# First full version: two-pass split-precision graph kernel with hand-placed semaphores across all five engine streams

A Trainium2 kernel in raw Bass, reviewed for correctness before it was run.

## The reference

~~~python
import numpy as np
import jax
import jax.numpy as jnp
def _softmax(x, axis=-1):
    return jax.nn.softmax(x, axis=axis)
def _gelu(x):
    return jax.nn.gelu(x, approximate=True)
def _silu(x):
    return jax.nn.silu(x)
def _sigmoid(x):
    return jax.nn.sigmoid(x)
def _layernorm(x, axis=-1, eps=1e-05):
    m = jnp.mean(x, axis=axis, keepdims=True)
    v = jnp.var(x, axis=axis, keepdims=True)
    return (x - m) / jnp.sqrt(v + eps)
def _scatter_add(tgt, idx, src, axis=0):
    return tgt.at[idx].add(src)
def _segment_sum(src, seg, n):
    return jax.ops.segment_sum(src, seg, n)
kernel_name = 'mk_adj_resnorm_d2_adj_r2_f09700'
def setup_inputs(seed: int=0):
    np.random.seed(seed)
    _w = jnp.asarray
    def _rec_inputs():
        import jax
        import jax.numpy as jnp
        _gk = jax.random.key(seed)
        x = -0.0005207 + 1.001 * jax.random.normal(jax.random.fold_in(_gk, 1), (4096, 128), jnp.float32)
        _a = jax.random.bernoulli(jax.random.fold_in(_gk, 2), 0.000976562, (4096, 4096))
        _a = jnp.logical_or(_a, jnp.eye(4096, dtype=bool))
        _af = _a.astype(jnp.float32)
        _af = _af * jax.random.uniform(jax.random.fold_in(_gk, 3), (4096, 4096), jnp.float32, 0.05, 1)
        adj = _af
        return (x, adj)
    x, adj = _rec_inputs()
    def _L0_gnn_setup():
        import jax, jax.numpy as jnp
        import numpy as np
        N = 4096
        D = 128
        L = 3
        def _cxin_conv(x, a, eps, W, b):
            ax = a @ x
            h = ax + (1.0 + eps[0]) * ax
            for i in range(L):
                h = jax.nn.relu(h @ W[i].T + b[i])
            return h
        key = jax.random.key(seed)
        ks = jax.random.split(key, 8)
        s = 1.0 / np.sqrt(D)
        return {'x1': jax.random.normal(ks[0], (N, D), jnp.float32), 'x2': jax.random.normal(ks[1], (N, D), jnp.float32), 'G1': jax.random.uniform(ks[2], (N, N), jnp.float32), 'G2': jax.random.uniform(ks[3], (N, N), jnp.float32), 'eps1': jnp.zeros((1,), jnp.float32), 'eps2': jnp.zeros((1,), jnp.float32), 'W1': jax.random.normal(ks[4], (L, D, D), jnp.float32) * s, 'b1': jnp.zeros((L, D), jnp.float32), 'W2': jax.random.normal(ks[5], (L, D, D), jnp.float32) * s, 'b2': jnp.zeros((L, D), jnp.float32), 'Wm': jax.random.normal(ks[6], (D, 2 * D), jnp.float32) * (1.0 / np.sqrt(2 * D)), 'bm': jnp.zeros((D,), jnp.float32)}
    _L0_gnn_all = _L0_gnn_setup()
    _L0_gnn_in = {k: v for k, v in _L0_gnn_all.items() if k in ('x2', 'eps1', 'eps2', 'W1', 'b1', 'W2', 'b2', 'Wm', 'bm')}
    del _L0_gnn_all
    def _L1_gnn_setup():
        import jax, jax.numpy as jnp
        import numpy as np
        key = jax.random.key(seed)
        k1, k2, k3, k4 = jax.random.split(key, 4)
        N, F_in, F_out = (4096, 128, 128)
        x = jax.random.normal(k1, (N, F_in), dtype=jnp.float32)
        adj = jax.random.uniform(k2, (N, N), dtype=jnp.float32)
        lim = 1.0 / np.sqrt(F_in)
        W = jax.random.uniform(k3, (F_out, F_in), dtype=jnp.float32, minval=-lim, maxval=lim)
        b = jax.random.uniform(k4, (F_out,), dtype=jnp.float32, minval=-lim, maxval=lim)
        return {'x': x, 'adj': adj, 'W': W, 'b': b}
    _L1_gnn_all = _L1_gnn_setup()
    _L1_gnn_in = {k: v for k, v in _L1_gnn_all.items() if k in ('W', 'b')}
    del _L1_gnn_all
    return {'x': x, 'adj': adj, 'L0_gnn_x2': _L0_gnn_in['x2'], 'L0_gnn_eps1': _L0_gnn_in['eps1'], 'L0_gnn_eps2': _L0_gnn_in['eps2'], 'L0_gnn_W1': _L0_gnn_in['W1'], 'L0_gnn_b1': _L0_gnn_in['b1'], 'L0_gnn_W2': _L0_gnn_in['W2'], 'L0_gnn_b2': _L0_gnn_in['b2'], 'L0_gnn_Wm': _L0_gnn_in['Wm'], 'L0_gnn_bm': _L0_gnn_in['bm'], 'L1_gnn_W': _L1_gnn_in['W'], 'L1_gnn_b': _L1_gnn_in['b']}
def reference(x, adj, L0_gnn_x2, L0_gnn_eps1, L0_gnn_eps2, L0_gnn_W1, L0_gnn_b1, L0_gnn_W2, L0_gnn_b2, L0_gnn_Wm, L0_gnn_bm, L1_gnn_W, L1_gnn_b):
    import jax
    import jax.numpy as jnp
    def _L0_gnn_ref(x1, x2, G1, G2, eps1, eps2, W1, b1, W2, b2, Wm, bm):
        import jax, jax.numpy as jnp
        import numpy as np
        N = 4096
        D = 128
        L = 3
        def _cxin_conv(x, a, eps, W, b):
            ax = a @ x
            h = ax + (1.0 + eps[0]) * ax
            for i in range(L):
                h = jax.nn.relu(h @ W[i].T + b[i])
            return h
        out1 = _cxin_conv(x1, G1, eps1, W1, b1)
        out2 = _cxin_conv(x2, G2, eps2, W2, b2)
        merged = jnp.concatenate((out1, out2), axis=1)
        return merged @ Wm.T + bm
    def _L1_gnn_ref(x, adj, W, b):
        import jax, jax.numpy as jnp
        import numpy as np
        N = adj.shape[0]
        adj = adj + jnp.eye(N, dtype=adj.dtype)
        deg = adj.sum(axis=1)
        deg_inv_sqrt = deg ** (-0.5)
        deg_inv_sqrt = jnp.where(jnp.isinf(deg_inv_sqrt), 0.0, deg_inv_sqrt)
        adj_normalized = deg_inv_sqrt[:, None] * adj * deg_inv_sqrt[None, :]
        support = x @ W.T + b
        return adj_normalized @ support
    x = _layernorm(x + _L0_gnn_ref(x, L0_gnn_x2, adj, adj, L0_gnn_eps1, L0_gnn_eps2, L0_gnn_W1, L0_gnn_b1, L0_gnn_W2, L0_gnn_b2, L0_gnn_Wm, L0_gnn_bm), axis=-1)
    x = _layernorm(x + _L1_gnn_ref(x, adj, L1_gnn_W, L1_gnn_b), axis=-1)
    return x
_drawn_inputs = setup_inputs
def setup_inputs(seed=0):
    import zlib
    import numpy as np
    out = dict(_drawn_inputs(seed))
    spreads = {'L0_gnn_b1': (0.0, 0.1), 'L0_gnn_b2': (0.0, 0.1), 'L0_gnn_bm': (0.0, 0.1)}
    factors = {}
    for name, (base, spread) in spreads.items():
        noise = np.random.default_rng([zlib.crc32(name.encode()), seed]).standard_normal(out[name].shape)
        drawn = base * np.exp(spread * noise) if base else spread * noise
        out[name] = jnp.asarray(drawn.astype(out[name].dtype))
    for name, factor in factors.items():
        out[name] = (out[name] * factor).astype(out[name].dtype)
    return out
~~~

## The kernel

A first version; none has passed the check yet.

The kernel streams the adjacency matrix twice. The first pass computes both aggregations, the row degrees, the three-layer MLPs, the merge and the first layernorm; the second multiplies the adjacency by the scaled support and applies the second layernorm. Each 32x32-transposed tile, except those of kind `F` in the second pass, is split into a rounded float32r high part (ScalarE) and a low part (GpSimd or VectorE), so that TensorE can use fast float32r products at near-fp32 accuracy. Chunk epilogues are spread over the next chunk's tiles, staging reuses idle buffers, and the freed `x` operand space becomes extra slots for the second pass.

~~~python
from contextlib import ExitStack
import concourse.bass as bass
from concourse import mybir
F32 = mybir.dt.float32
F32R = mybir.dt.float32r
ALU = mybir.AluOpType
ACT = mybir.ActivationFunctionType
AX = mybir.AxisListType
P = 128
LN_EPS = 1e-5
LAYERS = 3
ORDER = [(0, q) for q in range(6)] + [(1, q) for q in range(6)] + [(0, 6), (0, 7), (1, 6), (1, 7)]
KIND = ["P", "F", "P", "D", "P", "F", "P", "P"]
KINDS = [KIND[q] for _, q in ORDER]
PLAIN = [q for q in range(8) if KIND[q] == "F"]
UNITS = [ORDER[p] for p in range(0, len(ORDER), 2)]
def program(nc, x, adj, x2, eps1, eps2, W1, b1, W2, b2, Wm, bm, W, b, out, y_dram):
    N, D = x.shape
    G = 16
    CH = N // (32 * G)
    TB = 4
    UN = CH // 2
    UC = N // UN // 4
    QS = range(CH)
    PAIRS = CH // 2
    TILES = CH * CH
    assert D == P and UC == 256
    A_v = adj.rearrange("(u g h i) (v a k) -> u h v a i g k", u=UN, g=G, h=2, i=32, v=UN, a=4)
    x_stage = [t.rearrange("(v a t j) d -> v a j t d", v=UN, a=4, t=8, j=32) for t in (x, x2)]
    y_v = y_dram.rearrange("(u a b h j) d -> u h a j b d", u=UN, a=4, b=TB, h=2, j=32)
    out_v = out.rearrange("(u a b h j) d -> u h a j b d", u=UN, a=4, b=TB, h=2, j=32)
    with ExitStack() as ctx:
        def sb(name, shape, dt=F32, c=ctx):
            return c.enter_context(nc.sbuf_tensor(name, shape, dt))
        def sem(name):
            return ctx.enter_context(nc.semaphore(name))
        Sh = sb("S_hi", [P, CH, TB, D], F32R)
        Sl = sb("S_lo", [P, CH, TB, D], F32R)
        S32 = sb("S_plain", [P, 2, TB, D])
        hid = sb("hidden", [P, 2, TB * P])
        WT = sb("weights_T", [P, 9, P])
        ident = sb("ident", [P, P])
        quad_sum = sb("quad_sum", [P, P])
        bm_row = sb("bm_row", [P, D])
        b_row = sb("b_row", [P, D])
        vecs = sb("vecs", [2 * LAYERS, P])
        bT = sb("bias_T", [P, 2 * LAYERS])
        ax_scale = sb("ax_scale", [P, 2])
        deg_part = sb("deg_part", [P, UN, G])
        deg_quad = sb("deg_quad", [P, G])
        deg = sb("deg", [P, TB])
        deg_zero = sb("deg_zero", [P, TB])
        deg_pow = sb("deg_pow", [P, TB])
        dinv = sb("dinv", [P, TB])
        dinv_all = sb("dinv_all", [P, CH, TB])
        stats = sb("stats", [P, TB, 6])
        moments = sb("moments", [P, TB, 2])
        var_eps = sb("var_eps", [P, TB])
        rstd = sb("rstd", [P, TB])
        minus_half = sb("minus_half", [P, TB])
        R = sb("A_rows", [P, 2, G, UC])
        T = sb("A_cols", [P, 4, TB, G, 32])
        H = sb("A_hi", [P, 2, TB, G * 32], F32R)
        L = sb("A_lo", [P, 2, TB, G * 32], F32R)
        with ExitStack() as first:
            Xh1 = sb("x_hi", [P, CH, TB, D], F32R, first)
            Xl1 = sb("x_lo", [P, CH, TB, D], F32R, first)
            Xh2 = sb("x2_hi", [P, CH, TB, D], F32R, first)
            Xl2 = sb("x2_lo", [P, CH, TB, D], F32R, first)
        Xh, Xl = (Xh1, Xh2), (Xl1, Xl2)
        H2 = sb("A_hi_2", [P, TB, G * 32], F32R)
        y_in = sb("y_in", [P, 2, TB, D])
        sb("keep_x_hi", [P, 2, TB, D])
        L2 = sb("A_lo_2", [P, TB, G * 32], F32R)
        z_out = sb("z_out", [P, 2, TB, D])
        sb("keep_x_lo", [P, 2, TB, D])
        R2 = sb("A_rows_2", [P, 2, G, UC])
        R_slot = [R[:, 0], R[:, 1], R2[:, 0], R2[:, 1]]
        H_slot = [H[:, 0], H[:, 1], H2[:]]
        L_slot = [L[:, 0], L[:, 1], L2[:]]
        bank = [ctx.enter_context(nc.psum_tensor(f"bank{i}", [P, 512], F32)) for i in range(6)]
        acc, hidp, V, U = bank[0:2], bank[2:4], bank[4], bank[5]
        rows_in = [sem(f"rows_in{i}") for i in range(4)]
        x_in = [sem(f"x_in{v}") for v in range(UN)]
        weights_in = sem("weights_in")
        consts_in = sem("consts_in")
        xh_done, xl_done = sem("xh_done"), sem("xl_done")
        masks = sem("masks")
        scale_ready = sem("scale_ready")
        wt_done, wt_ready = sem("wt_done"), sem("wt_ready")
        t_done, deg_half = sem("t_done"), sem("deg_half")
        h_done = sem("h_done")
        pool_l, dve_l = sem("pool_l"), sem("dve_l")
        h_used, l_used, t_used = sem("h_used"), sem("l_used"), sem("t_used")
        acc1_done = sem("acc1_done")
        hid_ready, hid_done = sem("hid_ready"), sem("hid_done")
        deg_cols, deg_summed = sem("deg_cols"), sem("deg_summed")
        merged = sem("merged")
        norm_step, pow_done, y_done = sem("norm_step"), sem("pow_done"), sem("y_done")
        yt_done, yt_ready, support = sem("yt_done"), sem("yt_ready"), sem("support")
        s_step, sh_done, sl_done, yp_done = sem("s_step"), sem("sh_done"), sem("sl_done"), sem("yp_done")
        y_stored, plain_ready = sem("y_stored"), sem("plain_ready")
        prod_ready, prod_t = sem("prod_ready"), sem("prod_t")
        y_back = [sem(f"y_back{i}") for i in range(2)]
        norm2_step, pow2_done, out_ready = sem("norm2_step"), sem("pow2_done"), sem("out_ready")
        stored = [sem(f"stored{i}") for i in range(2)]
        NORM, SSTEP, NORM2 = 10, 2, 4
        x_stage_buf = [hid[:].rearrange("p t (s d) -> p (t s) d", d=D),
                       S32[:].rearrange("p t s d -> p (t s) d")]
        t3 = T[:, 3].rearrange("p t g i -> p (t g i)").rearrange("p (t s d) -> p t s d", t=2, d=D)
        stage = [x_stage_buf, [t3[:, 0], t3[:, 1]], x_stage_buf, x_stage_buf]
        w_stage = hid[:].rearrange("p t (s d) -> p (t s) d", d=D)
        w_last = S32[:, 0, 0, :]
        def before(p, kinds):
            return sum(KINDS[i] in kinds for i in range(p))
        NSPLIT, NPOOL, NDVE, NPLAIN = (before(16, k) for k in ("PD", "P", "D", "F"))
        def split_no(r, p):
            return NSPLIT * r + before(p, "PD")
        def low_made(eng, r, p):
            if KINDS[p] == "P":
                eng.wait_ge(pool_l, TILES + NPOOL * r + before(p, "P") + 1)
            else:
                eng.wait_ge(dve_l, NDVE * r + before(p, "D") + 1)
        def slot_free(eng, r, p, used):
            s = before(p, "PD")
            if isinstance(r, int) and r == 0 and s < 3:
                if s < 2:
                    eng.wait_ge(used, TILES - 1 + s)
                else:
                    eng.wait_ge(l_used, TILES)
            else:
                eng.wait_ge(used, TILES + split_no(r, p) - 2)
        block = ctx.enter_context(nc.Block())
        @block.sync
        def _(sp):
            def load_rows(slot, u, h, v):
                for a in range(4):
                    sp.dma_start(R_slot[slot][32 * a:32 * a + 32], A_v[u, h, v, a]).then_inc(rows_in[slot], 16)
            def load_x(v):
                for t in range(2):
                    for a in range(4):
                        sp.dma_start(stage[v][t][32 * a:32 * a + 32], x_stage[t][v, a]).then_inc(x_in[v], 16)
            def load_weights():
                for t, w in enumerate((W1, W2)):
                    sp.dma_start(w_stage[:, 3 * t:3 * t + 3, :], w.rearrange("l e d -> e l d")).then_inc(weights_in, 16)
                sp.dma_start(w_stage[:, 6:8, :], Wm.rearrange("e (s d) -> e s d", s=2)).then_inc(weights_in, 16)
                sp.dma_start(w_last, W).then_inc(weights_in, 16)
            load_x(0)
            load_rows(0, 0, 0, 0)
            load_x(1)
            sp.wait_ge(xl_done, 2)
            load_x(2)
            load_rows(1, 0, 0, 1)
            sp.wait_ge(deg_half, 2)
            load_rows(0, 0, 0, 2)
            sp.wait_ge(xl_done, 6)
            load_x(3)
            sp.wait_ge(deg_half, 4)
            load_rows(1, 0, 0, 3)
            sp.wait_ge(xl_done, 8)
            load_weights()
            def chunk_rows(c, u, h):
                for v in range(UN):
                    sp.wait_ge(deg_half, 8 * c + 2 * v - 2)
                    load_rows(v % 2, u, h, v)
            chunk_rows(1, 0, 1)
            with sp.Fori(1, UN) as u:
                for h in range(2):
                    chunk_rows(2 * u + h, u, h)
            def pair_rows(r):
                for n, (par, q) in enumerate(UNITS):
                    if isinstance(r, int) and n < 2:
                        sp.wait_ge(deg_half, TILES - 2 + 2 * n)
                    elif isinstance(r, int) and n < 4:
                        sp.wait_ge(l_used, TILES)
                    else:
                        sp.wait_ge(t_done, TILES + 16 * r + 2 * (n - 4) + 2)
                    load_rows(n % 4, r, par, q // 2)
            pair_rows(0)
            with sp.Fori(1, PAIRS) as r:
                pair_rows(r)
        @block.gpsimd
        def _(pool):
            nc.gpsimd.memset(ident[:], 0.0).then_inc(masks, 1)
            nc.gpsimd.memset(quad_sum[:], 0.0).then_inc(masks, 1)
            nc.gpsimd.memset(minus_half[:], -0.5).then_inc(masks, 1)
            pool.wait_ge(masks, 2)
            nc.gpsimd.affine_select(out=ident[:], in_=ident[:], compare_op=ALU.not_equal, fill=1.0, base=0,
                                    pattern=[[-1, P]], channel_multiplier=1).then_inc(masks, 1)
            for s in range(-3, 4):
                nc.gpsimd.affine_select(out=quad_sum[:], in_=quad_sum[:], compare_op=ALU.not_equal, fill=1.0,
                                        base=32 * s, pattern=[[-1, P]], channel_multiplier=1).then_inc(masks, 1)
                pool.wait_ge(masks, 8 + s)
            def low(dst, t, hi):
                return nc.gpsimd.tensor_tensor(dst.rearrange("p t n -> p (t n)"),
                                               t.rearrange("p t g i -> p (t g i)"),
                                               hi.rearrange("p t n -> p (t n)").bitcast(F32), ALU.subtract)
            def powers(pc):
                pool.wait_ge(norm_step, NORM * pc + 9)
                nc.gpsimd.tensor_tensor(rstd[:], var_eps[:], minus_half[:], ALU.pow).then_inc(pow_done, 1)
                nc.gpsimd.tensor_tensor(deg_pow[:], deg[:], minus_half[:], ALU.pow).then_inc(pow_done, 1)
            def chunk_low(c):
                start = isinstance(c, int) and c == 0
                for q in QS:
                    n = CH * c + q
                    pool.wait_ge(h_done, n + 1)
                    if not (start and q < 2):
                        pool.wait_ge(l_used, n - 1)
                    low(L[:, q % 2], T[:, q % 4], H[:, q % 2]).then_inc(pool_l, 1)
                    if q == 5 and not start:
                        powers(c - 1)
            chunk_low(0)
            with pool.Fori(1, CH) as c:
                chunk_low(c)
            def powers2(k):
                pool.wait_ge(norm2_step, NORM2 * k + NORM2)
                nc.gpsimd.tensor_tensor(rstd[:], var_eps[:], minus_half[:], ALU.pow).then_inc(pow2_done, 1)
            def pair_low(r):
                start = isinstance(r, int)
                for p, kind in enumerate(KINDS):
                    if kind == "P":
                        s = before(p, "PD") % 3
                        pool.wait_ge(h_done, TILES + split_no(r, p) + 1)
                        slot_free(pool, r, p, l_used)
                        low(L_slot[s], T[:, p % 4], H_slot[s]).then_inc(pool_l, 1)
                    if start and p == 6:
                        powers(CH - 1)
                    if not start and p == 4:
                        powers2(2 * r - 2)
                    if not start and p == 8:
                        powers2(2 * r - 1)
            pair_low(0)
            with pool.Fori(1, PAIRS) as r:
                pair_low(r)
            powers2(CH - 2)
            powers2(CH - 1)
        @block.scalar
        def _(act):
            nc_act = nc.scalar
            act.dma_start(bm_row[:], bm.rearrange("(o d) -> o d", o=1).to_broadcast([P, D])).then_inc(consts_in, 16)
            act.dma_start(b_row[:], b.rearrange("(o d) -> o d", o=1).to_broadcast([P, D])).then_inc(consts_in, 16)
            for t, (e, bias) in enumerate(((eps1, b1), (eps2, b2))):
                act.dma_start(ax_scale[:, t:t + 1], e.rearrange("(o d) -> o d", o=1).to_broadcast([P, 1])).then_inc(consts_in, 16)
                act.dma_start(vecs[LAYERS * t:LAYERS * t + LAYERS, :], bias).then_inc(consts_in, 16)
            def x_high(v):
                act.wait_ge(x_in[v], 128)
                for t in range(2):
                    dst = Xh[t][:, 2 * v:2 * v + 2].rearrange("p h b d -> p b h d")
                    nc_act.activation(dst, stage[v][t].rearrange("p (b h) d -> p b h d", h=2), ACT.Copy).then_inc(xh_done, 1)
            def high(dst, t):
                return nc_act.activation(dst.rearrange("p t n -> p (t n)"), t.rearrange("p t g i -> p (t g i)"), ACT.Copy)
            def take_ax(pc, t):
                if t == 0:
                    act.wait_ge(acc1_done, pc + 1)
                    if not (isinstance(pc, int) and pc == 0):
                        act.wait_ge(merged, pc)
                    else:
                        act.wait_ge(scale_ready, 1)
                        act.wait_ge(wt_done, 1)
                else:
                    act.wait_ge(l_used, CH * pc + CH)
                nc_act.activation(hid[:, t], acc[t][:], ACT.Copy, scale=ax_scale[:, t:t + 1]).then_inc(hid_ready, 1)
            def relu(pc, layer):
                for t in range(2):
                    act.wait_ge(hid_done, 2 * LAYERS * pc + 2 * layer + t + 1)
                    dst, src = hid[:, t], hidp[t][:]
                    if layer == LAYERS - 1:
                        dst = dst.rearrange("p (b a i) -> p a b i", a=4, b=TB)
                        src = src.rearrange("p (a b i) -> p a b i", a=4, b=TB)
                    i = LAYERS * t + layer
                    nc_act.activation(dst, src, ACT.Relu, bias=bT[:, i:i + 1]).then_inc(hid_ready, 1)
            def take_yt(pc, dst):
                act.wait_ge(yt_done, pc + 1)
                if not (isinstance(pc, int) and pc == 0):
                    act.wait_ge(support, pc)
                nc_act.activation(dst, U[:], ACT.Copy).then_inc(yt_ready, 1)
            def s_high(pc):
                act.wait_ge(s_step, SSTEP * pc + 2)
                nc_act.activation(Sh[:, pc], V[:].rearrange("p (b d) -> p b d", b=TB), ACT.Copy).then_inc(sh_done, 1)
            def store_y(pc, u, h, src):
                act.wait_ge(yp_done, pc + 1)
                for a in range(4):
                    act.dma_start(y_v[u, h, a], src[32 * a:32 * a + 32]).then_inc(y_stored, 16)
            def chunk_high(c, u=None, h=None):
                first = isinstance(c, int) and c == 0
                second = isinstance(c, int) and c == 1
                for q in QS:
                    n = CH * c + q
                    if first and q % 2 == 0:
                        x_high(q // 2)
                    act.wait_ge(t_done, n + 1)
                    if not (first and q < 2):
                        act.wait_ge(h_used, n - 1)
                    high(H[:, q % 2], T[:, q % 4]).then_inc(h_done, 1)
                    if first:
                        if q == 5:
                            act.wait_ge(wt_done, 1)
                            nc_act.activation(WT[:, 0:4].rearrange("p s d -> p (s d)"), hidp[0][:], ACT.Copy).then_inc(wt_ready, 1)
                            nc_act.activation(WT[:, 4:8].rearrange("p s d -> p (s d)"), hidp[1][:], ACT.Copy).then_inc(wt_ready, 1)
                            nc_act.activation(WT[:, 8], V[:, 0:P], ACT.Copy).then_inc(wt_ready, 1)
                            nc_act.activation(bT[:], V[:, P:P + 2 * LAYERS], ACT.Copy).then_inc(wt_ready, 1)
                            act.wait_ge(wt_ready, 4)
                        continue
                    pc = c - 1
                    if q == 0:
                        take_ax(pc, 0)
                        take_ax(pc, 1)
                    if q == 1:
                        relu(pc, 0)
                    if q == 2:
                        relu(pc, 1)
                        if not second:
                            s_high(pc - 1)
                    if q == 3:
                        relu(pc, 2)
                    if q == 4 and not second:
                        store_y(pc - 1, u, h, S32[:, 0])
                    if q == 7:
                        take_yt(pc, S32[:, 1].rearrange("p b d -> p (b d)"))
            chunk_high(0)
            chunk_high(1)
            with act.Fori(1, UN) as u:
                for h in range(2):
                    chunk_high(2 * u + h, u - 1, h)
            def take_prod(r, par):
                k = 2 * r + par
                act.wait_ge(l_used, TILES + split_no(r, ORDER.index((par, CH - 1))) + 1)
                if isinstance(r, int) and r == 0:
                    act.wait_ge(support, CH)
                    act.wait_ge(y_stored, 64 * CH)
                else:
                    act.wait_ge(prod_t, k - 1)
                nc_act.activation(hid[:, par].rearrange("p (b a i) -> p a b i", a=4, b=TB),
                                  acc[par][:].rearrange("p (a b i) -> p a b i", a=4, b=TB), ACT.Copy).then_inc(prod_ready, 1)
            def load_y(r, par):
                k = 2 * r + par
                if not (isinstance(r, int) and r == 0):
                    act.wait_ge(norm2_step, NORM2 * (k - 2) + 1)
                for a in range(4):
                    act.dma_start(y_in[32 * a:32 * a + 32, par], y_v[r, par, a]).then_inc(y_back[par], 16)
            def store_out(r, par):
                act.wait_ge(out_ready, 2 * r + par + 1)
                for a in range(4):
                    act.dma_start(out_v[r, par, a], z_out[32 * a:32 * a + 32, par]).then_inc(stored[par], 16)
            def pair_high(r):
                start = isinstance(r, int)
                for p, kind in enumerate(KINDS):
                    if kind != "F":
                        act.wait_ge(t_done, TILES + 16 * r + p + 1)
                        slot_free(act, r, p, h_used)
                        high(H_slot[before(p, "PD") % 3], T[:, p % 4]).then_inc(h_done, 1)
                    if start:
                        if p == 0:
                            take_ax(CH - 1, 0)
                            take_ax(CH - 1, 1)
                            s_high(CH - 2)
                        if p == 1:
                            relu(CH - 1, 0)
                        if p == 2:
                            relu(CH - 1, 1)
                            store_y(CH - 2, UN - 1, 0, S32[:, 0])
                        if p == 3:
                            relu(CH - 1, 2)
                        if p == 9:
                            take_yt(CH - 1, hid[:, 0])
                        if p == 10:
                            s_high(CH - 1)
                            store_y(CH - 1, UN - 1, 1, hid[:, 1].rearrange("p (b d) -> p b d", b=TB))
                            act.wait_ge(y_stored, 64 * CH)
                            act.wait_ge(l_used, TILES)
                    else:
                        if p == 0:
                            take_prod(r - 1, 1)
                        if p == 8:
                            store_out(r - 1, 0)
                        if p == 12:
                            store_out(r - 1, 1)
                    if p == 12:
                        load_y(r, 0)
                        load_y(r, 1)
                take_prod(r, 0)
            pair_high(0)
            with act.Fori(1, PAIRS) as r:
                pair_high(r)
            take_prod(PAIRS - 1, 1)
            store_out(PAIRS - 1, 0)
            store_out(PAIRS - 1, 1)
            for par in range(2):
                act.wait_ge(stored[par], 64 * PAIRS)
        @block.vector
        def _(dve):
            def transpose_tile(slot, half, src):
                return nc.vector.transpose(T[:, slot], src.rearrange("p g (b h j) -> p h b g j", h=2, j=32)[:, half])
            def low(dst, t, hi):
                return nc.vector.tensor_tensor(dst.rearrange("p t n -> p (t n)"),
                                               t.rearrange("p t g i -> p (t g i)"),
                                               hi.rearrange("p t n -> p (t n)").bitcast(F32), ALU.subtract)
            def x_low(v):
                dve.wait_ge(xh_done, 2 * v + 2)
                for t in range(2):
                    hi = Xh[t][:, 2 * v:2 * v + 2].rearrange("p h b d -> p b h d").bitcast(F32)
                    lo = Xl[t][:, 2 * v:2 * v + 2].rearrange("p h b d -> p b h d")
                    nc.vector.tensor_tensor(lo, stage[v][t].rearrange("p (b h) d -> p b h d", h=2), hi,
                                            ALU.subtract).then_inc(xl_done, 1)
            def steps(signal, base):
                count = [0]
                def step(ins):
                    count[0] += 1
                    ins.then_inc(signal, 1)
                    dve.wait_ge(signal, base + count[0])
                return step
            def moments_of(z, step):
                for i in range(TB):
                    last = nc.vector.bn_stats(stats[:, i], z[:, i])
                step(last)
                for i in range(TB):
                    last = nc.vector.bn_aggr(moments[:, i], stats[:, i])
                step(last)
                step(nc.vector.tensor_scalar(var_eps[:], moments[:, :, 1], LN_EPS, None, ALU.add))
            def norm1(pc, z):
                step = steps(norm_step, NORM * pc)
                dve.wait_ge(deg_summed, pc + 1)
                for a in range(4):
                    last = nc.vector.tensor_scalar(deg[32 * a:32 * a + 32], U[32 * a:32 * a + 32, 4 * a:4 * a + 4],
                                                   1.0, None, ALU.add)
                step(last)
                step(nc.vector.tensor_scalar(deg_zero[:], deg[:], 0.0, None, ALU.is_equal))
                step(nc.vector.tensor_tensor(deg[:], deg[:], deg_zero[:], ALU.add))
                dve.wait_ge(merged, pc + 1)
                if not (isinstance(pc, int) and pc == 0):
                    dve.wait_ge(y_stored, 64 * pc)
                step(nc.vector.tensor_tensor(z, V[:].rearrange("p (b d) -> p b d", b=TB),
                                             bm_row[:].unsqueeze(1).to_broadcast([P, TB, D]), ALU.add))
                step(nc.vector.tensor_tensor(z, z, Xh1[:, pc].bitcast(F32), ALU.add))
                step(nc.vector.tensor_tensor(z, z, Xl1[:, pc].bitcast(F32), ALU.add))
                moments_of(z, step)
            def norm1_end(pc, z):
                dve.wait_ge(pow_done, 2 * pc + 2)
                nc.vector.tensor_tensor(dinv[:], deg_pow[:], deg_zero[:], ALU.subtract).then_inc(norm_step, 1)
                for i in range(TB):
                    last = nc.vector.tensor_scalar(z[:, i], z[:, i], moments[:, i, 0:1], rstd[:, i:i + 1],
                                                   ALU.subtract, ALU.mult)
                last.then_inc(y_done, 1)
                dve.wait_ge(norm_step, NORM * pc + NORM)
                nc.vector.tensor_copy(dinv_all[:, pc], dinv[:])
            def support_end(pc, z):
                v4 = V[:].rearrange("p (b d) -> p b d", b=TB)
                step = steps(s_step, SSTEP * pc)
                dve.wait_ge(support, pc + 1)
                step(nc.vector.tensor_tensor(v4, v4, b_row[:].unsqueeze(1).to_broadcast([P, TB, D]), ALU.add))
                for i in range(TB):
                    last = nc.vector.tensor_scalar(v4[:, i], v4[:, i], dinv[:, i:i + 1], None, ALU.mult)
                step(last)
                dve.wait_ge(sh_done, pc + 1)
                nc.vector.tensor_tensor(Sl[:, pc], v4, Sh[:, pc].bitcast(F32), ALU.subtract).then_inc(sl_done, 1)
                dve.wait_ge(y_done, pc + 1)
                for i in range(TB):
                    last = nc.vector.scalar_tensor_tensor(z[:, i], v4[:, i], dinv[:, i:i + 1], z[:, i], ALU.mult, ALU.add)
                last.then_inc(yp_done, 1)
            def chunk_cols(c):
                first = isinstance(c, int) and c == 0
                second = isinstance(c, int) and c == 1
                for q in QS:
                    n, u = CH * c + q, q // 2
                    if first and q % 2 == 0:
                        x_low(u)
                    if first and q == 2:
                        dve.wait_ge(xl_done, 4)
                    if q % 2 == 0:
                        dve.wait_ge(rows_in[u % 2], 64 * (2 * c + u // 2 + 1))
                    if not (first and q < 4):
                        dve.wait_ge(pool_l, n - 3)
                    transpose_tile(q % 4, q % 2, R_slot[u % 2]).then_inc(t_done, 1)
                    if q == 0 and not first:
                        dve.wait_ge(deg_cols, c)
                    half = slice(8 * (q % 2), 8 * (q % 2) + 8)
                    nc.vector.tensor_reduce(deg_part[:, u, half], R_slot[u % 2][:, half], AX.X, ALU.add).then_inc(deg_half, 1)
                    if q == 2 and not (first or second):
                        support_end(c - 2, S32[:, 0])
                    if q == 6 and not first:
                        norm1(c - 1, S32[:, 0])
                    if q == 7:
                        if not first:
                            norm1_end(c - 1, S32[:, 0])
                            dve.wait_ge(deg_summed, c)
                        dve.wait_ge(deg_half, CH * c + CH)
                        nc.vector.tensor_reduce(deg_quad[:], deg_part[:].rearrange("p u g -> p g u"), AX.X,
                                                ALU.add).then_inc(deg_cols, 1)
            dve.wait_ge(consts_in, 96)
            nc.vector.tensor_scalar(ax_scale[:], ax_scale[:], 1.0, 1.0, ALU.add, ALU.add).then_inc(scale_ready, 1)
            chunk_cols(0)
            chunk_cols(1)
            with dve.Fori(2, CH) as c:
                chunk_cols(c)
            def plain(i):
                q = PLAIN[i]
                nc.vector.tensor_tensor(S32[:, 1 - i], Sh[:, q].bitcast(F32), Sl[:, q].bitcast(F32),
                                        ALU.add).then_inc(plain_ready, 1)
            def norm2(k, r, par):
                z = z_out[:, par]
                u4 = U[:].rearrange("p (b d) -> p b d", b=TB)
                step = steps(norm2_step, NORM2 * k)
                dve.wait_ge(prod_t, k + 1)
                dve.wait_ge(y_back[par], 64 * (r + 1))
                if not (isinstance(r, int) and r == 0):
                    dve.wait_ge(stored[par], 64 * r)
                for i in range(TB):
                    last = nc.vector.scalar_tensor_tensor(z[:, i], u4[:, i], dinv_all[:, k, i:i + 1], y_in[:, par, i],
                                                          ALU.mult, ALU.add)
                step(last)
                moments_of(z, step)
            def norm2_end(k, par):
                z = z_out[:, par]
                dve.wait_ge(pow2_done, k + 1)
                for i in range(TB):
                    last = nc.vector.tensor_scalar(z[:, i], z[:, i], moments[:, i, 0:1], rstd[:, i:i + 1],
                                                   ALU.subtract, ALU.mult)
                last.then_inc(out_ready, 1)
            def pair_cols(r, prev):
                start = isinstance(r, int)
                for p in range(16):
                    n = p // 2
                    if p % 2 == 0:
                        loads = 16 if n % 4 < 2 else 0
                        dve.wait_ge(rows_in[n % 4], 64 * (loads + 2 * r + n // 4 + 1))
                    if start and p < 4:
                        dve.wait_ge(pool_l, TILES - 3 + p)
                    else:
                        rr, pp = (r, p - 4) if p >= 4 else (r - 1, p + 12)
                        if KINDS[pp] == "F":
                            dve.wait_ge(t_used, NPLAIN * rr + before(pp, "F") + 1)
                        else:
                            low_made(dve, rr, pp)
                    transpose_tile(p % 4, p % 2, R_slot[n % 4]).then_inc(t_done, 1)
                    if p > 0 and KINDS[p - 1] == "D":
                        s = before(p - 1, "PD") % 3
                        dve.wait_ge(h_done, TILES + split_no(r, p - 1) + 1)
                        slot_free(dve, r, p - 1, l_used)
                        low(L_slot[s], T[:, (p - 1) % 4], H_slot[s]).then_inc(dve_l, 1)
                    if start:
                        if p == 0:
                            support_end(CH - 2, S32[:, 0])
                            dve.wait_ge(support, CH - 1)
                            dve.wait_ge(sl_done, CH - 1)
                            plain(0)
                        if p == 3:
                            dve.wait_ge(y_stored, 64 * (CH - 1))
                            plain(1)
                        if p == 6:
                            norm1(CH - 1, z_last)
                        if p == 8:
                            norm1_end(CH - 1, z_last)
                        if p == 11:
                            support_end(CH - 1, z_last)
                    else:
                        if p == 3:
                            norm2(2 * r - 2, r - 1, 0)
                        if p == 5:
                            norm2_end(2 * r - 2, 0)
                        if p == 8:
                            norm2(2 * r - 1, r - 1, 1)
                        if p == 10:
                            norm2_end(2 * r - 1, 1)
            z_last = hid[:, 1].rearrange("p (b d) -> p b d", b=TB)
            pair_cols(0, None)
            with dve.Fori(1, PAIRS) as r:
                pair_cols(r, r - 1)
            for par in range(2):
                norm2(CH - 2 + par, PAIRS - 1, par)
                norm2_end(CH - 2 + par, par)
        @block.tensor
        def _(pe):
            mm = nc.tensor.matmul
            def transpose_weights():
                pe.wait_ge(weights_in, 64)
                pe.wait_ge(consts_in, 96)
                pe.wait_ge(masks, 11)
                for i in range(8):
                    nc.tensor.transpose(hidp[i // 4][:, P * (i % 4):P * (i % 4) + P], w_stage[:, i], ident[:])
                nc.tensor.transpose(V[:, 0:P], w_last, ident[:])
                nc.tensor.transpose(V[:, P:P + 2 * LAYERS], vecs[:], ident[0:2 * LAYERS, 0:2 * LAYERS]).then_inc(wt_done, 1)
            def layer(pc, i):
                if i == 0 and isinstance(pc, int) and pc == 0:
                    pe.wait_ge(wt_ready, 4)
                for t in range(2):
                    pe.wait_ge(hid_ready, 2 * (LAYERS + 1) * pc + 2 * i + t + 1)
                    mm(hidp[t][:], WT[:, LAYERS * t + i], hid[:, t], start=True, stop=True).then_inc(hid_done, 1)
            def degrees(pc):
                pe.wait_ge(deg_cols, pc + 1)
                if not (isinstance(pc, int) and pc == 0):
                    pe.wait_ge(yt_ready, pc)
                mm(U[:, 0:G], quad_sum[:], deg_quad[:], start=True, stop=True).then_inc(deg_summed, 1)
            def merge(pc):
                pe.wait_ge(hid_ready, 2 * (LAYERS + 1) * (pc + 1))
                if not (isinstance(pc, int) and pc == 0):
                    pe.wait_ge(yp_done, pc)
                for i in range(TB):
                    for t in range(2):
                        last = mm(V[:, P * i:P * i + P], hid[:, t, P * i:P * i + P], WT[:, 2 * LAYERS + t],
                                  start=t == 0, stop=t == 1)
                last.then_inc(merged, 1)
            def transpose_y(pc, z):
                pe.wait_ge(y_done, pc + 1)
                for i in range(TB):
                    last = nc.tensor.transpose(U[:, P * i:P * i + P], z[:, i], ident[:])
                last.then_inc(yt_done, 1)
            def supports(pc, yt):
                pe.wait_ge(yt_ready, pc + 1)
                for i in range(TB):
                    last = mm(V[:, P * i:P * i + P], yt[:, P * i:P * i + P], WT[:, 8], start=True, stop=True)
                last.then_inc(support, 1)
            yt = S32[:, 1].rearrange("p b d -> p (b d)")
            def chunk_product(c):
                first = isinstance(c, int) and c == 0
                for q in QS:
                    n = CH * c + q
                    if first and q % 2 == 0:
                        pe.wait_ge(xl_done, q + 2)
                    pe.wait_ge(h_done, n + 1)
                    for t in range(2):
                        if q == 0 and not first:
                            pe.wait_ge(hid_ready, 2 * (LAYERS + 1) * (c - 1) + t + 1)
                        for kk in range(TB):
                            mm(acc[t][:], Xh[t][:, q, kk], H[:, q % 2, kk], start=q == 0 and kk == 0, stop=False)
                            last = mm(acc[t][:], Xl[t][:, q, kk], H[:, q % 2, kk], start=False, stop=False)
                    last.then_inc(h_used, 1)
                    if first:
                        if q == 5:
                            transpose_weights()
                    else:
                        if q < LAYERS:
                            layer(c - 1, q)
                        if q == 2:
                            degrees(c - 1)
                        if q == 3:
                            merge(c - 1)
                        if q == 6:
                            transpose_y(c - 1, S32[:, 0])
                        if q == 7:
                            supports(c - 1, yt)
                    pe.wait_ge(pool_l, n + 1)
                    for t in range(2):
                        for kk in range(TB):
                            last = mm(acc[t][:], Xh[t][:, q, kk], L[:, q % 2, kk], start=False, stop=q == 7 and kk == TB - 1)
                        if q == 7 and t == 0:
                            last.then_inc(acc1_done, 1)
                    last.then_inc(l_used, 1)
            chunk_product(0)
            with pe.Fori(1, CH) as c:
                chunk_product(c)
            def transpose_product(k, par):
                pe.wait_ge(prod_ready, k + 1)
                if par == 1:
                    pe.wait_ge(norm2_step, NORM2 * (k - 1) + 1)
                for i in range(TB):
                    last = nc.tensor.transpose(U[:, P * i:P * i + P], hid[:, par, P * i:P * i + P], ident[:])
                last.then_inc(prod_t, 1)
            def pair_product(r):
                start = isinstance(r, int)
                for p, (par, q) in enumerate(ORDER):
                    if start and p == 0:
                        pe.wait_ge(sh_done, CH - 1)
                        pe.wait_ge(sl_done, CH - 1)
                    if start and p == 13:
                        pe.wait_ge(sh_done, CH)
                        pe.wait_ge(sl_done, CH)
                    if q == 0:
                        if start:
                            pe.wait_ge(hid_ready, 2 * (LAYERS + 1) * (CH - 1) + par + 1)
                        else:
                            pe.wait_ge(prod_ready, 2 * r - 1 + par)
                    first, end = q == 0, q == 7
                    a = acc[par][:]
                    if KINDS[p] == "F":
                        i = PLAIN.index(q)
                        pe.wait_ge(t_done, TILES + 16 * r + p + 1)
                        if start:
                            pe.wait_ge(plain_ready, i + 1)
                        for kk in range(TB):
                            last = mm(a, S32[:, 1 - i, kk], T[:, p % 4, kk].rearrange("p g i -> p (g i)"),
                                      start=False, stop=False)
                        last.then_inc(t_used, 1)
                    else:
                        s = before(p, "PD") % 3
                        pe.wait_ge(h_done, TILES + split_no(r, p) + 1)
                        for kk in range(TB):
                            mm(a, Sh[:, q, kk], H_slot[s][:, kk], start=first and kk == 0, stop=False)
                            last = mm(a, Sl[:, q, kk], H_slot[s][:, kk], start=False, stop=False)
                        last.then_inc(h_used, 1)
                    if start:
                        if p in (0, 1, 2):
                            layer(CH - 1, p)
                        if p == 2:
                            degrees(CH - 1)
                        if p == 4:
                            merge(CH - 1)
                        if p == 8:
                            transpose_y(CH - 1, hid[:, 1].rearrange("p (b d) -> p b d", b=TB))
                        if p == 9:
                            supports(CH - 1, hid[:, 0])
                    else:
                        if p == 0:
                            transpose_product(2 * r - 2, 0)
                        if p == 6:
                            transpose_product(2 * r - 1, 1)
                    if KINDS[p] != "F":
                        low_made(pe, r, p)
                        for kk in range(TB):
                            last = mm(a, Sh[:, q, kk], L_slot[s][:, kk], start=False, stop=end and kk == TB - 1)
                        last.then_inc(l_used, 1)
            pair_product(0)
            with pe.Fori(1, PAIRS) as r:
                pair_product(r)
            transpose_product(CH - 2, 0)
            transpose_product(CH - 1, 1)
_INS = ["x", "adj", "L0_gnn_x2", "L0_gnn_eps1", "L0_gnn_eps2", "L0_gnn_W1", "L0_gnn_b1", "L0_gnn_W2", "L0_gnn_b2",
        "L0_gnn_Wm", "L0_gnn_bm", "L1_gnn_W", "L1_gnn_b"]
def kernel(**inputs):
    import numpy as np
    import concourse.bacc as bacc
    from concourse.bass_utils import run_bass_kernel_spmd as run
    nc = bacc.Bacc("TRN2", target_bir_lowering=False, num_devices=1)
    arrays, args = {}, []
    for name in _INS:
        a = np.ascontiguousarray(inputs[name])
        arrays["in_" + name] = a
        args.append(nc.dram_tensor("in_" + name, a.shape, mybir.dt.from_np(a.dtype), kind="ExternalInput").ap())
    shape = inputs["x"].shape
    args.append(nc.dram_tensor("out_0", shape, F32, kind="ExternalOutput").ap())
    args.append(nc.dram_tensor("y_scratch", shape, F32, kind="Internal").ap())
    program(nc, *args)
    return run(nc, [arrays], core_ids=[0]).results[0]["out_0"]
~~~

## The check

The check is the build for the chip, then a run in the instruction-level simulator with its race detector on. The run must end, and the outputs must be finite and agree with the reference within bounds. The ways it can end:

A. it passes
B. a data race: two accesses to the same memory (SBUF, PSUM or DRAM) that nothing orders, a PSUM bank conflict among them
C. a semaphore race: a wait that different increments can meet, or an increment or clear that is not ordered with a wait and can change what the wait sees
D. deadlock or hang: instructions wait on each other for ever, whether the build finds the cycle, the simulator stops, or the run times out
E. NaN or inf turns up in an output or on the way
F. wrong values: finite, but they differ from the reference by more than the check allows
G. a read of memory that was never written or still holds another tile's data, or an access out of bounds
H. the build refuses the kernel: no space, an operand or instruction that the hardware rules do not allow, or a check of the builder such as low-precision accumulation
I. the chip stops the program with an error

## The review, before the run

**Layout and numerics: safe.** The transpose gives `T[32a+j, b, g, i]`, whose contraction node is v·1024+a·256+b·64+half·32+j. `Xh[:, 2v+h, b]` and `y_v` use the same order. The last relu permutes (a b i) to (b a i), matching the merge. `quad_sum` adds the four partition groups, and `U[32a:, 4a:4a+4]` picks the correct degrees. Xh·H + Xl·H + Xh·L loses only the low-low term.

**Space: tight but plausible.** Fixed tensors take about 48.9 KB per partition. R, T, H and L take 98,304 B and the four X tensors 65,536 B. The sum is about 212.8 KB against about 208 KiB. H2/y_in/keep, L2/z_out/keep and R2 fit exactly over the X space, and chunks 6 and 7 of `x` are preserved.

**DMA semaphores: safe.** `rows_in` gets 4×16 = 64 per load. Each reload waits for `deg_half` or `t_done` after the previous contents were consumed. `x_in` reaches 128, `consts_in` 96 and `weights_in` 64. `y_stored`, `y_back` and `stored` have no overlapping generations.

**VectorE chains: safe.** `norm1` makes nine steps and `dinv` the tenth, matching `NORM = 10`. `norm2` makes four. Read-after-write steps wait on their own semaphore. U and V pass between PE, ACT and DVE through `deg_summed`, `merged`, `y_done`, `yt_ready`, `support` and `yp_done`.

**T slots: safe.** `dve.wait_ge(pool_l, n - 3)` proves that the low part of tile n-4 is finished. `T[:, 3]` as staging is closed by `xl_done`.

**H slots: not closed.** ACT writes `H[:, q % 2]`. It has two readers: PE's products and GpSimd's `low(L[:, q % 2], T[:, q % 4], H[:, q % 2])`. Before rewriting the slot for tile n, ACT waits only for `t_done >= n+1` and `h_used >= n-1`.
- `h_used` is incremented after the H products of tile n-2, before PE reaches `pe.wait_ge(pool_l, n + 1)` for that tile. It therefore proves only the low parts through tile n-3.
- `t_done` proves the low parts only through tile n-4.
- The low part of tile n-2, which reads the slot being rewritten, is unordered with the write.

With n = 2, ACT waits for `h_used >= 1` and `t_done >= 3`. DVE's third transpose has no `pool_l` wait because `first and q < 4`. Nothing links GpSimd's read for tile 0 to ACT's second write of `H[:, 0]`. Timing will usually hide this, since the third transpose comes late, but no semaphore orders it. `slot_free(act, r, p, h_used)` repeats the omission in the second pass wherever three split tiles are adjacent.

**Chunk 0 weight staging: a wait cycle.**
- At q = 5 ACT executes `act.wait_ge(wt_done, 1)`.
- `wt_done` comes from `transpose_weights()`, which needs `weights_in >= 64`.
- SP issues `load_weights()` only after `sp.wait_ge(xl_done, 8)`, because the weights reuse `hid` and `S32`, which stage x block 3.
- `xl_done` gains two per block, so 8 needs `x_low(3)`. That waits for `xh_done >= 8`, hence `x_high(3)`.
- ACT reaches `x_high(3)` only at q = 6, after the blocked q = 5 wait.

ACT, PE, SP and DVE therefore wait in a ring, with `xh_done` at 6. GpSimd then stalls for `h_done >= 7`. The run cannot finish even if the H overlap is never reported.

**Which comes first.** The unordered H rewrite happens at tile 2; the ring closes around tiles 5 and 6. A detector that follows semaphore ordering and stops at its first finding reports the H slot. One that reports only at the end would leave the stall as the visible failure.

**Least trusted place:** reuse of `H` guarded only by `h_used`, followed closely by the q = 5 weight wait.

Chances: A 1%, B 50%, C 1%, D 43%, E 0.5%, F 0.5%, G 1%, H 2.5%, I 0.5%.

Forecast: B

## The result

The version failed with a data race.

~~~text
RaceCondition: Single-core race (core 0)
WRITE(A_hi) without proper synchronization with prior op READ(A_hi) which is Pool instruction #17, but this WRITE is only synchronized with Pool instructions through #4.
Prior Instruction I-595 :  PL TensorTensor wait:S[h_done]>=1 out=[dt.float32r@A_lo_set:[[4096, 128], [1, 2048]]] in=[dt.float32@A_cols_set:[[8192, 128], [1, 2048]], dt.float32@A_hi_set:[[4096, 128], [1, 2048]]] op=AluOpType.subtract  update:S[pool_l]++1
Current Instruction I-818 : ACT Activation wait:S[h_used]>=1 out=[dt.float32r@A_hi_set:[[4096, 128], [1, 2048]]] in=[dt.float32@A_cols_set+4096:[[8192, 128], [1, 2048]], 0, 1, 0] func=ActivationFunctionType.Copy  update:S[h_done]++1
~~~

## The repair

A later version passed the same check. Against the failing version:

~~~diff
--- before.py
+++ after.py
@@ -43,7 +43,6 @@
         quad_sum = sb("quad_sum", [P, P])
         bm_row = sb("bm_row", [P, D])
         b_row = sb("b_row", [P, D])
-        vecs = sb("vecs", [2 * LAYERS, P])
         bT = sb("bias_T", [P, 2 * LAYERS])
         ax_scale = sb("ax_scale", [P, 2])
         deg_part = sb("deg_part", [P, UN, G])
@@ -54,7 +53,8 @@
         dinv = sb("dinv", [P, TB])
         dinv_all = sb("dinv_all", [P, CH, TB])
         stats = sb("stats", [P, TB, 6])
-        moments = sb("moments", [P, TB, 2])
+        mean = sb("mean", [P, TB])
+        mean_diff = sb("mean_diff", [P, TB])
         var_eps = sb("var_eps", [P, TB])
         rstd = sb("rstd", [P, TB])
         minus_half = sb("minus_half", [P, TB])
@@ -104,13 +104,14 @@
         y_back = [sem(f"y_back{i}") for i in range(2)]
         norm2_step, pow2_done, out_ready = sem("norm2_step"), sem("pow2_done"), sem("out_ready")
         stored = [sem(f"stored{i}") for i in range(2)]
-        NORM, SSTEP, NORM2 = 10, 2, 4
+        NORM, SSTEP, NORM2 = 11, 2, 5
         x_stage_buf = [hid[:].rearrange("p t (s d) -> p (t s) d", d=D),
                        S32[:].rearrange("p t s d -> p (t s) d")]
         t3 = T[:, 3].rearrange("p t g i -> p (t g i)").rearrange("p (t s d) -> p t s d", t=2, d=D)
         stage = [x_stage_buf, [t3[:, 0], t3[:, 1]], x_stage_buf, x_stage_buf]
         w_stage = hid[:].rearrange("p t (s d) -> p (t s) d", d=D)
         w_last = S32[:, 0, 0, :]
+        biases = S32[0:2 * LAYERS, 0, 1, :]
         def before(p, kinds):
             return sum(KINDS[i] in kinds for i in range(p))
         NSPLIT, NPOOL, NDVE, NPLAIN = (before(16, k) for k in ("PD", "P", "D", "F"))
@@ -130,6 +131,15 @@
                     eng.wait_ge(l_used, TILES)
             else:
                 eng.wait_ge(used, TILES + split_no(r, p) - 2)
+        def low_was_made(eng, r, p):
+            split = [i for i in range(16) if KINDS[i] != "F"]
+            s = before(p, "PD")
+            if s >= 3:
+                low_made(eng, r, split[s - 3])
+            elif not isinstance(r, int):
+                low_made(eng, r - 1, split[s - 3])
+            elif s < 2:
+                eng.wait_ge(pool_l, TILES - 1 + s)
         block = ctx.enter_context(nc.Block())
         @block.sync
         def _(sp):
@@ -145,6 +155,8 @@
                     sp.dma_start(w_stage[:, 3 * t:3 * t + 3, :], w.rearrange("l e d -> e l d")).then_inc(weights_in, 16)
                 sp.dma_start(w_stage[:, 6:8, :], Wm.rearrange("e (s d) -> e s d", s=2)).then_inc(weights_in, 16)
                 sp.dma_start(w_last, W).then_inc(weights_in, 16)
+                for t, bias in enumerate((b1, b2)):
+                    sp.dma_start(biases[LAYERS * t:LAYERS * t + LAYERS], bias).then_inc(weights_in, 16)
             load_x(0)
             load_rows(0, 0, 0, 0)
             load_x(1)
@@ -196,7 +208,7 @@
                                                t.rearrange("p t g i -> p (t g i)"),
                                                hi.rearrange("p t n -> p (t n)").bitcast(F32), ALU.subtract)
             def powers(pc):
-                pool.wait_ge(norm_step, NORM * pc + 9)
+                pool.wait_ge(norm_step, NORM * pc + 10)
                 nc.gpsimd.tensor_tensor(rstd[:], var_eps[:], minus_half[:], ALU.pow).then_inc(pow_done, 1)
                 nc.gpsimd.tensor_tensor(deg_pow[:], deg[:], minus_half[:], ALU.pow).then_inc(pow_done, 1)
             def chunk_low(c):
@@ -239,9 +251,8 @@
             nc_act = nc.scalar
             act.dma_start(bm_row[:], bm.rearrange("(o d) -> o d", o=1).to_broadcast([P, D])).then_inc(consts_in, 16)
             act.dma_start(b_row[:], b.rearrange("(o d) -> o d", o=1).to_broadcast([P, D])).then_inc(consts_in, 16)
-            for t, (e, bias) in enumerate(((eps1, b1), (eps2, b2))):
+            for t, e in enumerate((eps1, eps2)):
                 act.dma_start(ax_scale[:, t:t + 1], e.rearrange("(o d) -> o d", o=1).to_broadcast([P, 1])).then_inc(consts_in, 16)
-                act.dma_start(vecs[LAYERS * t:LAYERS * t + LAYERS, :], bias).then_inc(consts_in, 16)
             def x_high(v):
                 act.wait_ge(x_in[v], 128)
                 for t in range(2):
@@ -291,9 +302,10 @@
                     act.wait_ge(t_done, n + 1)
                     if not (first and q < 2):
                         act.wait_ge(h_used, n - 1)
+                        act.wait_ge(pool_l, n - 1)
                     high(H[:, q % 2], T[:, q % 4]).then_inc(h_done, 1)
                     if first:
-                        if q == 5:
+                        if q == 7:
                             act.wait_ge(wt_done, 1)
                             nc_act.activation(WT[:, 0:4].rearrange("p s d -> p (s d)"), hidp[0][:], ACT.Copy).then_inc(wt_ready, 1)
                             nc_act.activation(WT[:, 4:8].rearrange("p s d -> p (s d)"), hidp[1][:], ACT.Copy).then_inc(wt_ready, 1)
@@ -348,6 +360,7 @@
                     if kind != "F":
                         act.wait_ge(t_done, TILES + 16 * r + p + 1)
                         slot_free(act, r, p, h_used)
+                        low_was_made(act, r, p)
                         high(H_slot[before(p, "PD") % 3], T[:, p % 4]).then_inc(h_done, 1)
                     if start:
                         if p == 0:
@@ -413,10 +426,14 @@
                 for i in range(TB):
                     last = nc.vector.bn_stats(stats[:, i], z[:, i])
                 step(last)
-                for i in range(TB):
-                    last = nc.vector.bn_aggr(moments[:, i], stats[:, i])
-                step(last)
-                step(nc.vector.tensor_scalar(var_eps[:], moments[:, :, 1], LN_EPS, None, ALU.add))
+                even, odd = stats[:, :, 0:3], stats[:, :, 3:6]
+                nc.vector.tensor_tensor(mean[:], even[:, :, 1], odd[:, :, 1], ALU.add)
+                nc.vector.tensor_tensor(mean_diff[:], even[:, :, 1], odd[:, :, 1], ALU.subtract)
+                step(nc.vector.tensor_tensor(var_eps[:], even[:, :, 2], odd[:, :, 2], ALU.add))
+                nc.vector.tensor_scalar(mean[:], mean[:], 0.5, None, ALU.mult)
+                nc.vector.tensor_tensor(mean_diff[:], mean_diff[:], mean_diff[:], ALU.mult)
+                step(nc.vector.tensor_scalar(var_eps[:], var_eps[:], 1.0 / D, LN_EPS, ALU.mult, ALU.add))
+                step(nc.vector.scalar_tensor_tensor(var_eps[:], mean_diff[:], 0.25, var_eps[:], ALU.mult, ALU.add))
             def norm1(pc, z):
                 step = steps(norm_step, NORM * pc)
                 dve.wait_ge(deg_summed, pc + 1)
@@ -438,7 +455,7 @@
                 dve.wait_ge(pow_done, 2 * pc + 2)
                 nc.vector.tensor_tensor(dinv[:], deg_pow[:], deg_zero[:], ALU.subtract).then_inc(norm_step, 1)
                 for i in range(TB):
-                    last = nc.vector.tensor_scalar(z[:, i], z[:, i], moments[:, i, 0:1], rstd[:, i:i + 1],
+                    last = nc.vector.tensor_scalar(z[:, i], z[:, i], mean[:, i:i + 1], rstd[:, i:i + 1],
                                                    ALU.subtract, ALU.mult)
                 last.then_inc(y_done, 1)
                 dve.wait_ge(norm_step, NORM * pc + NORM)
@@ -486,7 +503,7 @@
                         dve.wait_ge(deg_half, CH * c + CH)
                         nc.vector.tensor_reduce(deg_quad[:], deg_part[:].rearrange("p u g -> p g u"), AX.X,
                                                 ALU.add).then_inc(deg_cols, 1)
-            dve.wait_ge(consts_in, 96)
+            dve.wait_ge(consts_in, 64)
             nc.vector.tensor_scalar(ax_scale[:], ax_scale[:], 1.0, 1.0, ALU.add, ALU.add).then_inc(scale_ready, 1)
             chunk_cols(0)
             chunk_cols(1)
@@ -513,7 +530,7 @@
                 z = z_out[:, par]
                 dve.wait_ge(pow2_done, k + 1)
                 for i in range(TB):
-                    last = nc.vector.tensor_scalar(z[:, i], z[:, i], moments[:, i, 0:1], rstd[:, i:i + 1],
+                    last = nc.vector.tensor_scalar(z[:, i], z[:, i], mean[:, i:i + 1], rstd[:, i:i + 1],
                                                    ALU.subtract, ALU.mult)
                 last.then_inc(out_ready, 1)
             def pair_cols(r, prev):
@@ -572,13 +589,12 @@
         def _(pe):
             mm = nc.tensor.matmul
             def transpose_weights():
-                pe.wait_ge(weights_in, 64)
-                pe.wait_ge(consts_in, 96)
+                pe.wait_ge(weights_in, 96)
                 pe.wait_ge(masks, 11)
                 for i in range(8):
                     nc.tensor.transpose(hidp[i // 4][:, P * (i % 4):P * (i % 4) + P], w_stage[:, i], ident[:])
                 nc.tensor.transpose(V[:, 0:P], w_last, ident[:])
-                nc.tensor.transpose(V[:, P:P + 2 * LAYERS], vecs[:], ident[0:2 * LAYERS, 0:2 * LAYERS]).then_inc(wt_done, 1)
+                nc.tensor.transpose(V[:, P:P + 2 * LAYERS], biases, ident[0:2 * LAYERS, 0:2 * LAYERS]).then_inc(wt_done, 1)
             def layer(pc, i):
                 if i == 0 and isinstance(pc, int) and pc == 0:
                     pe.wait_ge(wt_ready, 4)
@@ -625,7 +641,7 @@
                             last = mm(acc[t][:], Xl[t][:, q, kk], H[:, q % 2, kk], start=False, stop=False)
                     last.then_inc(h_used, 1)
                     if first:
-                        if q == 5:
+                        if q == 7:
                             transpose_weights()
                     else:
                         if q < LAYERS:
~~~

## Which parts matter

Each of these was run through the same check:

- only the part of the repair at lines 107 to 133 (from `NORM, SSTEP, NORM2 = 10, 2, 4`) of the failing version: failed with a data race, as before

## Why

**The fault.** In the first pass each slot `H[:, q % 2]` has two readers. PE multiplies by it, and GpSimd subtracts it in `low(L[:, q % 2], T[:, q % 4], H[:, q % 2])`. ACT rewrites the slot two tiles later, but of the two readers it asks only about PE:

`act.wait_ge(t_done, n + 1)`
`act.wait_ge(h_used, n - 1)`

**Which tiles the message names.** The prior instruction waits `S[h_done]>=1`, which is `n + 1` for n = 0. It is the low part of tile 0, reading slot 0. The current one waits `S[h_used]>=1`, which is `n - 1` for n = 2. Its source is `A_cols_set+4096`. A slot of `T` holds 4·16·32 = 2048 elements per partition, so +4096 is slot 2, again tile 2. Its destination is slot 0 of `A_hi`.

**Why nothing orders them.**
- PE gives `h_used` = 1 after the high products of tile 0. In its code this stands ahead of `pe.wait_ge(pool_l, n + 1)`, so PE has learned nothing yet about tile 0's low part.
- DVE gives `t_done` = 3 with no wait on GpSimd, because `if not (first and q < 4)` skips `pool_l` for tiles 0 to 3.
- The `x_in[1]` wait before it leads back to SP, which issues `load_x(1)` ahead of all its own waits.

So ACT's write is ordered behind none of GpSimd's low parts. What Pool instructions up to #4 are cannot be read from the message.

The gap is not confined to the start. For general n, `h_used >= n - 1` covers low parts through tile n-3 and `t_done >= n + 1` through n-4. The low part needed is that of n-2. At q = 1 of the chunks after the first, the `l_used` wait in `take_ax` has already covered it.

**What removes it.** In `chunk_high` the repair adds `act.wait_ge(pool_l, n - 1)`. Every first-pass low part increments `pool_l` once on completion, so n-1 increments mean the low parts of tiles 0 to n-2 are done, including the slot's last GpSimd reader. That is a real ordering and does not merely silence the check.

**The second pass.** `slot_free(act, r, p, h_used)` has the same omission. Where the three positions before p are all split tiles, the old reader sits at p-3 and `t_done` reaches only p-4. By `KINDS` this is p = 15, and p = 0 of every later trip. At p = 0 of a later trip, though, the old reader is p = 13 of the trip before, and the `l_used` wait in `take_prod(r, 0)` at the end of that trip already covers it, so p = 15 is the one left open. At p = 0 of the first trip, tile 62's low part is also open. `low_was_made(act, r, p)` closes these. No run shows a race reported there.

**The run of a part.** Lines 107 to 133 alone, which define `low_was_made` but never call it, still fail with a data race. The definition, the `NORM` constants and the `biases` view cure nothing alone. No run isolates the two calls to wait.

**A second hazard (not run alone).** In the failing version ACT stands at `act.wait_ge(wt_done, 1)` in q = 5, ahead of its own `x_high(3)` in q = 6. `wt_done` needs `load_weights()`, which SP holds behind `sp.wait_ge(xl_done, 8)`. That needs DVE's `x_low(3)`, which needs ACT's `x_high(3)`. The repair moves both the ACT and PE sides to `if q == 7:`. This has no part in the reported race, but by the code the run could not have ended without it.

**Unrelated to the race.** Replacing `bn_aggr` and `moments` with hand-computed `mean` and variance, with the new step counts, is one such change. Moving `vecs` into `biases`, with the 96/64 counts exchanged, is another. Whether either was needed is not shown.

The smallest change for the printed report is the one `pool_l` wait (not run); the ring would be expected next.

## On a chip

It could do harm: if GpSimd is still reading `H` when ACT overwrites it, the low part becomes one tile minus another tile's high part, and the sums are silently wrong. The Trainium skill's architecture overview says the engines run in parallel and synchronise only through semaphores, and its GPSIMD page measures a 2048-element fp32 `tensor_tensor` add at about 4.5 µs, so the read lasts long. Whether the overlap occurs in a given run is timing that nothing shown measures.

## The review in hindsight

The forecast was right, and so was the cause, down to the tile: the review worked n = 2 as "`h_used >= 1` and `t_done >= 3`", the write the tool reported. The deciding step was listing both readers of `H` and asking what each awaited count proves about the other one. It saw that `h_used` is raised "before PE reaches `pe.wait_ge(pool_l, n + 1)`", so PE's progress cannot stand in for GpSimd's.

It also found the weight-staging ring and had to choose between B and D. Ordering the two by tile favoured B for a detector that stops at its first finding, since the race lies at tile 2 and the ring closes at tiles 5 and 6.

One remark was weaker: "Timing will usually hide this". Its reason, a late third transpose, concerns tile 2 only. The same two waits leave the gap open at most later tiles, and no durations were worked out there. The second-pass remark was right for p = 15 but not counted out; `KINDS` gives the candidate positions, and the wait in `take_prod(r, 0)` closes p = 0 of the later trips.

## What to carry to other kernels

When a buffer has readers on two engines, the writer that reuses it needs proof that both are done. For each awaited count, find where in the signalling engine's code the increment stands relative to that engine's own waits: an increment placed before a wait takes no proof from that wait. Check the first tiles separately, because start-up conditions that skip a wait also drop the indirect ordering it gave. A helper that is defined but not called changes nothing, as the run of that part alone showed.
